# A change to a kernel

A Trainium2 kernel in raw Bass. Each change is traced through the code before it is run; then its result is given, and at the end why.

## The inputs

From the reference program:

~~~python
kernel_name = 'mk_adj_preln_d2_adj_r2_fd6dc4'
~~~

The reference program's inputs, by name, type and shape:

~~~text
x: float32 [8, 1024, 256]
adj: int32 [8, 1024, 1024]
L0_gnn_attn_w: float32 [3, 512]
L0_gnn_attn_b: float32 [3]
L0_gnn_W1: float32 [3, 256, 1024]
L0_gnn_b1: float32 [3, 1024]
L0_gnn_W2: float32 [3, 1024, 256]
L0_gnn_b2: float32 [3, 256]
L0_gnn_g1: float32 [3, 256]
L0_gnn_beta1: float32 [3, 256]
L0_gnn_g2: float32 [3, 256]
L0_gnn_beta2: float32 [3, 256]
L1_gnn_W: float32 [256, 256]
L1_gnn_a: float32 [512, 1]
~~~

## The kernel

This version passes the check below. Parts that the changes do not touch are left out, as marked.

~~~python
import math
from contextlib import ExitStack
import concourse.bass as bass
from concourse import mybir
P = 128
BATCH, N, D = 8, 1024, 256
LAYERS, FF = 3, 1024
NT = N // P
KD = D // P
FT = FF // P
HALF = N // 2
HT = NT // 2
# ... lines 13 to 16 left out
NF = 2 * FT
LAG = 2
GRING = 3
ORDER = [(0, 0), (1, 0), (0, 1), (1, 1), (0, 2), (2, 0), (0, 3), (1, 2), (2, 1), (3, 0), (1, 3), (2, 2),
         (3, 1), (4, 0), (2, 3), (3, 2), (4, 1), (5, 0), (3, 3), (4, 2), (5, 1), (6, 0), (4, 3), (5, 2),
         (7, 0), (6, 1), (7, 1), (6, 2), (7, 2), (5, 3), (6, 3), (7, 3)]
STEPS = len(ORDER)
# ... lines 24 to 29 stand in the diff
END = 24
FREE_FB = {0, 7, 30, 31}
TAIL = {30, 31}
def is_gat(k):
    return ORDER[k][1] == LAYERS
def ffn_index(k):
    return sum(not is_gat(i) for i in range(k))
def bank_uses(k):
    return sum(8 if is_gat(i) else 12 for i in range(k))
def variant(q):
    return "tail" if q in TAIL else "late" if q in LATE else "very late" if q in VERY_LATE else "ahead" if q in AHEAD else "early"
HALF_CARRY = {0, 7, 30, 31}
RB_CARRY = {0, 30, 31}
CARRY = {0} | {k for k in range(1, STEPS) if is_gat(k - 1) or k in VERY_LATE}
# ... lines 44 to 58 stand in the diff
UNITS_FE = {11: (0, 1), 12: (2,), 13: (3,), 14: (4, 5), 15: (6,), 16: (7,), 17: (8,), 18: (9, 10), 19: (11,),
            20: (12,), 21: (13, 14), 22: (15,)}
UNITS_FL = {12: (0, 1), 13: (2,), 14: (3,), 15: (4, 5), 16: (6,), 17: (7,), 18: (8, 9), 19: (10,),
# ... lines 62 to 68 stand in the diff
MAX_TB = {3: (0, 1, 2, 3), 4: (4, 5), 5: (6, 7)}
SHIFT_TB = {4: (0, 1), 5: (2, 3), 6: (4, 5), 7: (6, 7)}
UNITS_TB = {6: (0, 1), 7: (2, 3), END: (4, 5, 6, 7, 8, 9, 10, 11)}
MAX_F8 = {5: (0, 1), 6: (2, 3), 7: (4, 5), 8: (6,), 9: (7,)}
MAX_G6 = {2: (0,), 3: (1, 2, 3), 4: (4,), 5: (5, 6), 6: (7,)}
SHIFT_G6 = {4: (0, 1), 5: (2, 3), END: (4, 5, 6, 7)}
UNITS_G6 = {7: (0, 1), END: (2, 3, 4, 5, 6, 7)}
MAX_GL = {4: (0, 1), 5: (2, 3), 6: (4, 5), 7: (6, 7)}
# ... lines 77 to 89 stand in the diff
    q = k + 1
    if q >= STEPS:
        return dict(col=None, ct=None, s1=None, sj=None, row={}, units={}, shift={})
    v = variant(q)
    if q == 30:
        return dict(col=None, ct=0, s1=1, sj=1, row=MAX_TA, units=UNITS_TA, shift=SHIFT_TA)
    if q == 31:
        return dict(col=1, ct=2, s1=4, sj=3, row=MAX_TB, units=UNITS_TB, shift=SHIFT_TB)
    if q == 8:
        return dict(col=None, ct=1, s1=3, sj=5, r2=4, row=MAX_F8, units=UNITS_FE, shift=SHIFT_F8)
# ... lines 100 to 106 stand in the diff
        if is_gat(k) and k in GAT_AT:
            return dict(col=None, ct=0, s1=1, sj=2, row=MAX_GX, units=UNITS_GE, shift=SHIFT_GE)
        if is_gat(k):
            return dict(col=None, ct=0, s1=2, sj=3, row=MAX_GE, units=UNITS_GE, shift=SHIFT_GE)
        if k in CARRY:
            return dict(col=None, ct=0, s1=1, sj=3, row=MAX_FD, units=UNITS_FE, shift=SHIFT_FE)
        if q + 1 in AHEAD:
            return dict(col=None, ct=0, s1=1, sj=2, row=MAX_FC, units=UNITS_FC, shift=SHIFT_FC)
        return dict(col=None, ct=0, s1=1, sj=2, row=MAX_FE, units=UNITS_FE, shift=SHIFT_FE)
    if v == "late":
        return dict(col=3, ct=4, s1=5, sj=6, row=MAX_FL, units=UNITS_FL, shift=SHIFT_FL)
    if k in GAT_FFN_LATE:
        return dict(col=15, ct=16, s1=17, sj=18, row=MAX_FG, units=UNITS_FG, shift=SHIFT_FG)
    if not is_gat(k):
        return dict(col=None, ct=12, s1=13, sj=14, row=MAX_FV, units=UNITS_FV, shift=SHIFT_FV)
    return dict(col=END, ct=END, s1=END, sj=END, row={END: ALL8}, units={END: TO12}, shift={END: ALL8})
def carried(k):
# ... lines 124 to 130 stand in the diff
        return {1: (8, 9, 10, 11), 2: (12, 13), 3: (14, 15)}
    if k - 1 in GAT_FFN_LATE:
        return {0: (8, 9, 10, 11), 1: (12, 13), 2: (14, 15)}
    return {0: (12, 13), 1: (14, 15)}
def three_banks(q):
    return q > 0 and q not in CARRY and not is_gat(q - 1) and q - 1 not in GAT_AT
def score_bank(q, u):
    if q in RB_CARRY:
# ... lines 139 to 146 stand in the diff
def same_bank(q, u):
    return max((v for v in range(u) if score_bank(q, v) == score_bank(q, u)), default=None)
def build(nc, x, adj, attn_w, attn_b, W1, b1, W2, b2, g1, beta1, g2, beta2, gatW, gata, out):
    f32, f16, bf16, i32 = mybir.dt.float32, mybir.dt.float16, mybir.dt.bfloat16, mybir.dt.int32
    ALU, ACT = mybir.AluOpType, mybir.ActivationFunctionType
    x_v = x.rearrange("b (t p) d -> b p t d", p=P)
# ... lines 153 to 157 left out
    with ctx:
# ... lines 159 to 196 left out
        s1 = sb("s1", [P, NT])
# ... lines 198 to 220 left out
        v2, vn, va = (hTf[:, i * 4 * D:(i + 1) * 4 * D].bitcast(f32).rearrange("p (r d) -> p r d", r=2)
# ... lines 222 to 254 left out
        BANK = {"TH": THf, "TP": TPf, "R0": RB[:, 0:HALF], "R1": RB[:, HALF:N]}
# ... lines 256 to 297 left out
        exp_done = sem("exp_done")
# ... lines 299 to 302 left out
        elu_exp = sem("elu_exp")
        elu_max = sem("elu_max")
# ... lines 305 to 323 left out
        x_done = sem("x_done")
# ... lines 325 to 331 left out
        elu_sum = sem("elu_sum")
# ... lines 333 to 343 left out
        def layer(k):
            return ORDER[k][1]
# ... lines 346 to 354 left out
        def slot(k):
            return ORDER[k][0] % 3
        def fi(k):
            return ffn_index(k)
        def next_of(k):
            g, l = ORDER[k]
# ... lines 361 to 365 left out
        def _(sp):
            def load_x(g):
                if g > 0:
                    sp.wait_ge(nm_done, 8 * (g - 1) + 1)
                for h in range(2):
                    sp.dma_start(xx[:, g % 3, HT * h:HT * (h + 1), 0:D],
                                 x_v[g][:, HT * h:HT * (h + 1), :]).then_inc(x0_ready, 16)
# ... lines 373 to 437 left out
            def step(k):
                g, l = ORDER[k]
# ... lines 440 to 445 left out
                if k in GAT_AT:
# ... lines 447 to 451 left out
                    elif gg == 6:
# ... lines 453 to 485 left out
                else:
                    later = [i for i in range(k + 1, STEPS) if not is_gat(i)]
                    if later:
# ... lines 489 to 491 left out
                        if layer(k) != ln:
# ... lines 493 to 495 left out
                            sp.wait_ge(f2_done, HT * fi(k) + HT)
# ... lines 497 to 503 left out
        def _(pool):
# ... lines 505 to 526 left out
            def ln_rstd(kind, i, j):
# ... lines 528 to 530 left out
                pool.tensor_scalar(ve[:, kind, c], mv[:, kind, c, 1], 1.0, EPS,
                                   op0=ALU.mult, op1=ALU.add).then_inc(eps_done[kind], 1)
                pool.tensor_scalar(ng[:, kind, c], mv[:, kind, c, 0], -1.0, 0.0,
                                   op0=ALU.mult, op1=ALU.add).then_inc(eps_done[kind], 1)
# ... lines 535 to 540 left out
            def affine(kind, k, t):
# ... lines 542 to 545 left out
                if t == 0:
                    pool.wait_ge(s, 32 * (fi(k) + 1))
                    if kind == LN2 and layer(k) == LAYERS - 1:
                        pool.tensor_scalar(gb[:, 1, :], gb[:, 1, :], 1.0, -1.0, op0=ALU.mult, op1=ALU.add)\
                            .then_inc(less_one, 1)
                        pool.wait_ge(less_one, ORDER[k][0] + 1)
# ... lines 552 to 557 left out
                pool.tensor_tensor(out=o, in0=v, in1=gb[:, 1, :], op=ALU.add).then_inc(aff_done[kind], 1)
# ... lines 559 to 561 left out
                pool.tensor_tensor(out=d, in0=d, in1=notib[:, :], op=ALU.mult).then_inc(dfix_done, 1)
            def x1_add(g, t):
                if t == 0:
                    pool.wait_ge(x1_ready, 16 * (g + 1))
                pool.wait_ge(aff_done[1], 8 * fi(STEP_OF[(g, 2)]) + t + 1)
                v = x1_of(g)[:, t, :]
                pool.tensor_tensor(out=v, in0=v, in1=xx[:, g % 3, t, 0:D], op=ALU.add).then_inc(x1_done, 1)
# ... lines 569 to 577 stand in the diff
                ln_rstd(LN2, fi(k), 2)
                ln_rstd(LN2, fi(k), 3)
                for t in range(HT, NT):
                    affine(LN2, k, t)
            def ffn_step(k):
                i = fi(k)
                raw, gat = RAW_AT.get(k), GAT_AT.get(k)
                def x1_pair(j):
                    if gat is not None:
# ... lines 587 to 590 left out
                low_first = not (k + 1 in VERY_LATE and raw is not None)
# ... lines 592 to 597 left out
                else:
# ... lines 599 to 602 left out
                    if k in GAT_FFN_LATE:
# ... lines 604 to 607 left out
                early = k + 1 not in VERY_LATE
                for n in range(NF):
                    if n == 11:
                        ln_rstd(LN2, i, 0)
                    if raw is not None and early and n in (1, 3, 5, 7):
# ... lines 613 to 617 left out
                    if n == 1:
                        if early:
# ... lines 620 to 622 left out
                        if k in GAT_FFN_LATE:
                            ln_rstd(LNG, gat, 2)
                            ln_rstd(LNG, gat, 3)
                    if raw is not None and early:
# ... lines 627 to 629 left out
                    if gat is not None and early and n in (1, 3, 5, 7):
# ... lines 631 to 636 left out
                    if n == (9 if k in GAT_FFN_LATE else 5) and k in SUM_AT:
# ... lines 638 to 642 left out
            def gat_step(k):
                g = ORDER[k][0]
                gat = GAT_AT.get(k)
                if gat is not None:
# ... lines 647 to 649 left out
                    for t in range(HT):
# ... lines 651 to 675 left out
            def node_sum(g):
                acc = csum[:, g % 2, :]
                v = xx[:, g % 3, :, 0:D]
                for t in range(1, NT):
# ... lines 680 to 683 left out
                    pool.tensor_tensor(out=acc, in0=v[:, 0, :] if t == 1 else acc, in1=v[:, t, :],
                                       op=ALU.add).then_inc(part_done, 1)
            def biases():
# ... lines 687 to 689 left out
                pool.tensor_tensor(out=b2f, in0=b2f, in1=bef, op=ALU.add).then_inc(bb_done, 1)
            def gat_weight():
                gwf = hTf[:, 0:1024].bitcast(f32)
                gwh, gwl = (gw[:, i, :, :].rearrange("p k d -> p (k d)") for i in range(2))
                pool.tensor_scalar(gwf, gwf, W_SCALE, 0.0, op0=ALU.mult, op1=ALU.add).then_inc(gw_step, 1)
# ... lines 695 to 711 left out
        def _(act):
            def normalise(kind, k, t):
# ... lines 714 to 717 left out
                elif kind == LNR:
# ... lines 719 to 729 left out
            def ht_high(k, j):
# ... lines 731 to 733 left out
                if j == 0 and k > 0 and is_gat(k - 1):
                    act.wait_ge(o_ready, 8 * (ORDER[k - 1][0] + 1))
# ... lines 736 to 750 left out
            def exps(q, u):
                h, jt = divmod(u, NT)
                act.wait_ge(x_done, 16 * q + u + 1)
                v = pw[:, jt, h * HALF:(h + 1) * HALF]
                act.activation(v, v, ACT.Exp, bias=sj2[:, q % 2, jt:jt + 1]).then_inc(exp_done, 1)
            def r2_copy(q):
                act.wait_ge(row1_done, q + 1)
                if q > 0:
                    act.wait_ge(x_done, 16 * q)
# ... lines 760 to 765 left out
            def shifted_mask(q, it):
                act.wait_ge(cc_done, 2 * q + it // HT + 1)
# ... lines 768 to 776 left out
            def elu(g, t):
                act.wait_ge(elu_min, 8 * g + t + 1)
                act.activation(vn[:, t % 2, :], vn[:, t % 2, :], ACT.Exp).then_inc(elu_exp, 1)
                act.activation(va[:, t % 2, :], v2[:, t % 2, :], ACT.Relu, scale=rden[:, t:t + 1])\
                   .then_inc(elu_max, 1)
# ... lines 782 to 794 left out
            def opening(k):
                tabs = prep_tables(k)
                low = k > 0 and not is_gat(k - 1)
                first = NT if k in CARRY else NT + 2
                kept = [u for us in carried(k).values() for u in us] if is_gat(k) or k in HALF_CARRY else []
                for u in range(NT, 2 * NT):
                    if low and u in range(first, first + 4):
                        normalise(LN2, k - 1, u - first + HT)
                    if u not in kept:
                        exps(k, u)
                    if u == NT + 6 and tabs["s1"] == 1 and k not in CARRY and not is_gat(k):
                        r2_copy(k + 1)
            def shifts(k, at):
                for it in prep_tables(k)["shift"].get(at, ()):
                    shifted_mask(k + 1, it)
            def closing(k):
                if k + 1 < STEPS:
                    tabs = prep_tables(k)
                    if tabs["s1"] == END:
                        r2_copy(k + 1)
                    if k in GAT_FFN_LATE:
                        for u in range(NT):
                            exps(k + 1, u)
                        shifts(k, END)
                        return
                    if k + 1 in HALF_CARRY:
                        for u in range(2 if k == 29 else 0, NT):
                            exps(k + 1, u)
                        shifts(k, END)
                        return
                    shifts(k, END)
                    done = [u for at, us in tabs["units"].items() if is_gat(k) and at < NT for u in us]
                    for u in range(len(done), NT):
                        exps(k + 1, u)
            def ffn_step(k):
                tabs = prep_tables(k)
                raw, gat = RAW_AT.get(k), GAT_AT.get(k)
                early = k + 1 not in VERY_LATE
                opening(k)
                for t in range(NT):
                    if k in HALF_CARRY:
                        for u in carried(k).get(t, ()):
                            exps(k, u)
                    if raw is not None and k + 1 in VERY_LATE and t % 2 == 1:
# ... lines 839 to 845 left out
                    if tabs.get("r2", tabs["s1"]) == t and (t > 1 or k in CARRY):
                        r2_copy(k + 1)
                    shifts(k, t)
                    if t == 7 and k in GAT_FFN_LATE:
                        normalise_pair(LNG, gat, 0)
                for n in range(NF):
                    if n != 2:
                        gelu(k, n)
                    if n == 1:
                        ht_high(k, 2)
                        if k in GAT_FFN_LATE:
# ... lines 857 to 859 left out
                    if k in GAT_FFN_LATE:
# ... lines 861 to 866 left out
                    if n == (4 if k in GAT_FFN_LATE else 3):
                        ht_high(k, 3)
                    if k < 2 and n in (5, 12):
                        piece_high(2 * k + n // 12)
                    if tabs["s1"] == 8 + n:
                        r2_copy(k + 1)
# ... lines 873 to 883 stand in the diff
                            gat_pair(gat, n // 2 - 2)
                        if n in (7, 9, 11, 13):
                            gat_values(gat, (n - 7) // 2)
                    if n == 12:
                        normalise_pair(LN2, k, 0)
                    if n == 14:
                        normalise_pair(LN2, k, 1)
                closing(k)
            def gat_step(k):
                g = ORDER[k][0]
                tabs = prep_tables(k)
                gat = GAT_AT.get(k)
                opening(k)
                if gat is not None:
# ... lines 898 to 912 left out
                    elu(g, 6)
                    gat_values(gat, 1)
                    gat_pair(gat, 2)
                    normalise_pair(LNG, gat, 3)
                    elu(g, 7)
                    exps(k + 1, 0)
# ... lines 919 to 929 stand in the diff
                for t in range(NT):
                    if half and k != 6 and tabs["s1"] < t and tabs["s1"] == t - 1:
                        r2_copy(k + 1)
                    elu(g, t)
                    for u in carried(k).get(t, ()):
                        exps(k, u)
                    if k == 6 and t == 2:
                        r2_copy(k + 1)
                    if not half and tabs["s1"] == t:
                        r2_copy(k + 1)
                    shifts(k, t)
                    if not half:
                        for u in tabs["units"].get(t, ()):
                            exps(k + 1, u)
# ... lines 944 to 954 left out
            for it in range(HT):
                shifted_mask(0, it)
            for u in range(NT):
                exps(0, u)
            for it in range(HT, NT):
# ... lines 960 to 966 left out
        def _(dve):
            col_count = [0]
            def statistics(kind, i, tiles, src):
                for t in tiles:
# ... lines 971 to 973 left out
                for t in tiles:
                    dve.wait_ge(bs_done[kind], 8 * i + t + 1)
                    dve.bn_aggr(mv[:, kind, t, :], st[:, kind, t % 2, :]).then_inc(st_done[kind], 1)
            def residual1(k, t):
# ... lines 978 to 984 left out
                dve.scalar_tensor_tensor(out=xc[:, k % 2, t, :], in0=o[:, 0:D], scalar=rden[:, t:t + 1],
                                         in1=xx[:, slot(k), t, 0:D], op0=ALU.mult, op1=ALU.add)\
# ... lines 987 to 989 left out
            def residual2(k, t):
                i = fi(k)
                dve.wait_ge(f2_done, HT * i + t // 2 + 1)
                dve.wait_ge(aff_done[0], 8 * i + t + 1)
                v = xc[:, k % 2, t, :]
                o = OB[(t % HT) // 2][:, (t % 2) * D:(t % 2 + 1) * D]
                ins = dve.scalar_tensor_tensor(out=v, in0=o, scalar=1.0 / W_SCALE, in1=v, op0=ALU.mult,
                                               op1=ALU.add)
# ... lines 998 to 1002 left out
            def scores(q, t):
                g, l = ORDER[q]
                src = xx[:, g % 3, t, 0:D]
                if l == 0:
                    dve.wait_ge(norm_done[LNR], 8 * g + t + 1)
                elif l == LAYERS:
                    dve.wait_ge(wv_done, 4 * g + t // 2 + 1)
                else:
                    dve.wait_ge(aff_done[1], 8 * fi(STEP_OF[(g, l - 1)]) + t + 1)
                n = scores_made[0]
                scores_made[0] += 1
                if n > 0:
                    dve.wait_ge(si_done, n)
                dve.tensor_tensor_reduce(out=junk[:, 0, :], in0=src, in1=aw[:, l, 0, :], scale=1.0,
                                         scalar=0.0, op0=ALU.mult, op1=ALU.add,
                                         accum_out=sc[:, q % 4, 1, t:t + 1]).then_inc(si_done, 1)
                if n > 0:
                    dve.wait_ge(sc_done, n)
                dve.tensor_tensor_reduce(out=junk[:, 1, :], in0=src, in1=aw[:, l, 1, :], scale=1.0,
                                         scalar=0.0, op0=ALU.mult, op1=ALU.add,
                                         accum_out=sc[:, q % 4, 0, t:t + 1]).then_inc(sc_done, 1)
            scores_made = [0]
            def col(ins):
# ... lines 1026 to 1028 left out
            def columns(q):
# ... lines 1030 to 1032 left out
                n = col(dve.tensor_copy(c3[:, :, 0, :], v))
                dve.wait_ge(col_step, n)
                n = col(dve.tensor_tensor(out=cr[:, :, :], in0=v, in1=c3[:, :, 0, :], op=ALU.subtract))
                dve.wait_ge(col_step, n)
                n = col(dve.tensor_copy(c3[:, :, 1, :], cr[:, :, :]))
# ... lines 1038 to 1043 left out
            def constants(q):
# ... lines 1045 to 1047 left out
                if l < LAYERS:
                    ins = dve.tensor_scalar(s1[:, :], sc[:, q % 4, 1, :], ab[:, l:l + 1], None, ALU.add)
                else:
                    ins = dve.tensor_copy(s1[:, :], sc[:, q % 4, 1, :])
                dve.wait_ge(col_step, col(ins))
            def row_max(q, t):
                g, l = ORDER[q]
# ... lines 1055 to 1063 left out
                dve.tensor_tensor_reduce(out=mj[:, n % 2, :], in0=row_bank(q)[:, :], in1=nm[:, g % 3, t, :],
                                         scale=1.0, scalar=-3e38, op0=ALU.add, op1=ALU.max,
                                         accum_out=M[:, t:t + 1]).then_inc(max_done, 1)
            def shift_columns(q, h):
                c = slice(HT * h, HT * (h + 1))
                dve.wait_ge(max_done, 8 * q + HT * (h + 1))
                if layer(q) == LAYERS:
                    dve.tensor_scalar(ef[:, ORDER[q][0] % 2, c], M[:, c], NOEDGE / 2, None, ALU.is_lt)
                n = col(dve.tensor_tensor(out=um[:, 0, c], in0=s1[:, c], in1=M[:, c], op=ALU.add))
                dve.wait_ge(col_step, n)
                n = col(dve.scalar_tensor_tensor(out=um[:, 1, c], in0=um[:, 0, c], scalar=SLOPE,
                                                 in1=um[:, 0, c], op0=ALU.mult, op1=ALU.max))
                dve.wait_ge(col_step, n)
                dve.tensor_tensor(out=cc[:, c], in0=s1[:, c], in1=um[:, 1, c], op=ALU.subtract)\
                   .then_inc(cc_done, 1)
            def score(q, u):
                h, jt = divmod(u, NT)
# ... lines 1081 to 1083 left out
                dve.scalar_tensor_tensor(out=pw[:, jt, half], in0=r2s[:, half],
                                         scalar=sj8[:, q % 2, jt:jt + 1],
                                         in1=b,
                                         op0=ALU.max, op1=ALU.add).then_inc(x_done, 1)
# ... lines 1088 to 1092 left out
            def g_low(k, n):
                i = NF * fi(k) + n
                dve.wait_ge(ghi_done, i + 1)
                dve.tensor_tensor(out=gT[:, i % GRING, 1, :], in0=FB[i % 2][:, :], in1=gT[:, i % GRING, 0, :],
                                  op=ALU.subtract).then_inc(glo_odd if n % 2 else glo_even, 1)
# ... lines 1098 to 1113 left out
            def gat_edges(g):
                dve.wait_ge(dg_ready, 16 * (g + 1))
                dve.tensor_scalar(dgm[:, :], dgi[:, :], 0.0, NOEDGE, ALU.is_equal, ALU.mult)\
                   .then_inc(dg_step, 1)
                dve.wait_ge(dg_step, 9 * g + 1)
                for t in range(NT):
                    d = nm[:, g % 3, t, t * P:(t + 1) * P]
                    dve.scalar_tensor_tensor(out=d, in0=ident[:, :], scalar=dgm[:, t:t + 1], in1=d,
                                             op0=ALU.mult, op1=ALU.add).then_inc(dg_step, 1)
# ... lines 1123 to 1130 left out
            def elu_a(k, t):
                g = ORDER[k][0]
# ... lines 1133 to 1140 left out
                dve.scalar_tensor_tensor(out=den[:, t:t + 1], in0=e, scalar=float(N), in1=o[:, D:D + 1],
                                         op0=ALU.mult, op1=ALU.add).then_inc(den_done, 1)
                dve.scalar_tensor_tensor(out=v2[:, t % 2, :], in0=csum[:, g % 2, :], scalar=e,
                                         in1=o[:, 0:D], op0=ALU.mult, op1=ALU.add)\
                   .then_inc(ob_free, 1)
                dve.wait_ge(den_done, n)
                dve.reciprocal(rden[:, t:t + 1], den[:, t:t + 1]).then_inc(rden_done, 1)
                dve.wait_ge(rden_done, 8 * k + t + 1)
# ... lines 1149 to 1154 stand in the diff
                               nm2[:, 6144:8192].bitcast(f16))
                if i % 2 == 0:
                    for kd in range(KD):
                        c = slice(kd * FF, (kd + 1) * FF)
                        ins = dve.scalar_tensor_tensor(out=lo[:, c], in0=raw[:, c], scalar=g1s[:, 1 + i // 2, kd:kd + 1],
                                                       in1=hi[:, c], op0=ALU.mult, op1=ALU.subtract)
                else:
                    ins = dve.scalar_tensor_tensor(out=lo, in0=raw, scalar=W_SCALE, in1=hi, op0=ALU.mult,
                                                   op1=ALU.subtract)
                ins.then_inc(piece_lo, 1)
            def mask_rows(q, tiles):
                for t in tiles:
                    row_max(q, t)
                    if t % HT == HT - 1:
                        shift_columns(q, t // HT)
            def tile_scores(k, at):
                if k == 0 or is_gat(k - 1) or next_of(k - 1) is None:
                    return
# ... lines 1173 to 1181 stand in the diff
                    scores(next_of(k - 1), t)
            def prepare(k, at):
                tabs = prep_tables(k)
                tile_scores(k, at)
                if tabs["col"] == at:
                    columns(k + 1)
                if tabs["ct"] == at:
                    cT_copy(k + 1)
                    constants(k + 1)
                mask_rows(k + 1, tabs["row"].get(at, ()))
            def early_columns(k):
                if k + 2 < STEPS and (variant(k + 2) == "early" or k + 2 == 30):
                    columns(k + 2)
            def finish(k):
                tabs = prep_tables(k)
                q = k + 1
                if q >= STEPS:
                    return
                if tabs["col"] == END:
                    columns(q)
                    cT_copy(q)
                    constants(q)
                mask_rows(q, tabs["row"].get(END, ()))
                for u in tabs["units"].get(END, ()):
                    score(q, u)
            def unit_scores(k, at):
                for u in prep_tables(k)["units"].get(at - 1, ()):
                    score(k + 1, u)
            def ffn_step(k):
                raw, gat = RAW_AT.get(k), GAT_AT.get(k)
                nxt = next_of(k)
                early = k + 1 not in VERY_LATE
                for t in range(NT):
                    if t in (4, 6):
                        ht_low(k, t // 2 - 2)
                    if t == 7:
                        prepare(k, 7)
                        g_low(k, 0)
                    residual1(k, t)
                    if t < 7:
                        prepare(k, t)
                    for u in carried(k).get(t, ()):
                        score(k, u)
                    if raw is not None and not early:
                        if t % 2 == 0:
                            raw_statistics(raw, t // 2)
                        edges(raw, t)
                    if k == 0 and t in (3, 5, 6):
# ... lines 1230 to 1238 stand in the diff
                    if k in GAT_FFN_LATE:
                        if n == 0:
                            gat_statistics(gat, 2)
                            gat_statistics(gat, 3)
                        if n in (1, 5):
                            ht_low(k, 2 + n // 5)
                        if n in (1, 2, 3, 5):
                            gat_low(gat, (1, 2, 3, 5).index(n))
                        if n == 6:
                            gat_edges(gat)
                        if n in (4, 5, 6, 7):
                            j = (4, 5, 6, 7).index(n)
                            scores(GAT_STEP[gat], 2 * j)
# ... lines 1252 to 1270 stand in the diff
                    if n == 14 and k in SUM_AT and k not in GAT_FFN_LATE:
                        gat_sum(SUM_AT[k])
                    if n == 10:
                        statistics2(k, 0)
                    if n == 11:
                        statistics2(k, 1)
                    if raw is not None:
                        if not early:
                            if n < 4:
                                scores(RAW_STEP[raw], 2 * n)
                                scores(RAW_STEP[raw], 2 * n + 1)
                            if n == 3:
                                columns(k + 1)
                        else:
# ... lines 1285 to 1287 left out
                                edges(raw, n - 1)
                                edges(raw, n)
                            if n >= 8:
                                scores(RAW_STEP[raw], n - 8)
                    if gat is not None and early:
                        if n in (0, 2, 4, 6):
# ... lines 1294 to 1307 stand in the diff
                if k in GAT_FFN_LATE:
                    unit_scores(k, END)
                for t in range(HT, NT):
                    residual2(k, t)
                if k not in GAT_FFN_LATE:
                    unit_scores(k, END)
                statistics2(k, 2)
                statistics2(k, 3)
                if k in GAT_FFN_LATE:
                    gat_sum(gat)
                early_columns(k)
                finish(k)
                if k + 2 in AHEAD:
                    mask_rows(k + 2, MAX_AHEAD[END])
                elif nxt is not None and k + 3 not in AHEAD:
                    if k in GAT_FFN_LATE:
                        scores(nxt, 0)
                        scores(nxt, 1)
                    scores(nxt, 2)
                    scores(nxt, 3)
            def gat_step(k):
                gat = GAT_AT.get(k)
                for t in range(NT):
# ... lines 1331 to 1336 stand in the diff
                    if early_units:
                        for u in carried(k).get(t, ()):
                            score(k, u)
                    if k == 30 and t < 2:
                        scores(31, 4 + 2 * t)
                        scores(31, 5 + 2 * t)
                    prepare(k, t)
                    if not early_units:
                        for u in carried(k).get(t, ()):
                            score(k, u)
                    for u in prep_tables(k)["units"].get(t, ()):
                        score(k + 1, u)
                    if k == 29 and t == 3:
# ... lines 1350 to 1358 stand in the diff
                if k == 6:
                    finish(k)
                    tile_scores(k, END)
                    early_columns(k)
                    return
                early_columns(k)
                finish(k)
# ... lines 1366 to 1376 left out
            def bias_sum(l):
                dve.wait_ge(bw_done, l + 1)
                dve.tensor_tensor(out=b1c[:, l, :], in0=TPf[:, 0:FT], in1=b1c[:, l, :], op=ALU.add)\
# ... lines 1380 to 1388 left out
            for j in range(NT // 2):
                scores(0, 2 * j)
                scores(0, 2 * j + 1)
# ... lines 1392 to 1412 left out
        def _(pe):
# ... lines 1414 to 1428 left out
                ins.then_inc(bw_done, 1)
                tp_after.append((b1c_done, l + 1))
            def aggregate(k, t, nodes=range(NT)):
                s = slot(k)
                u = bank_uses(k) + t
                if u >= 2 and nodes[0] == 0:
# ... lines 1435 to 1445 stand in the diff
            def transpose_h(k, j):
                pe.wait_ge(norm_done[LN1], 8 * fi(k) + 2 * j + 2)
                if th_after:
                    pe.wait_ge(*th_after[-1])
                for i in range(2):
                    for d in range(KD):
# ... lines 1452 to 1455 left out
            def hidden(k, n):
                h, f = divmod(n, FT)
                i = NF * fi(k) + n
                if n == 0:
                    if fi(k) == 0:
                        pe.wait_ge(w0_lo, 2)
                    elif weight_loads(k) > 0:
# ... lines 1463 to 1476 left out
            def second(k, n):
                h, f = divmod(n, FT)
                i = NF * fi(k) + n
                for b in range(2):
                    if i in (0, HT) and b == 0:
                        pe.wait_ge(w0_lo, 3 + i // HT)
# ... lines 1483 to 1508 left out
                for t in range(NT):
                    ins = mm(bank[:, t * P:(t + 1) * P], sel[32 * v:32 * v + 32, t, :],
                             cT[32 * v:32 * v + 32, :], True, True)
                ins.then_inc(done, 1)
            def spread_s1(q):
                pe.wait_ge(cT_done, q + 1)
# ... lines 1515 to 1521 stand in the diff
                    pe.wait_ge(cT_done, q + 1)
                    if q > 0:
                        pe.wait_ge(max_done, 8 * q)
                        pe.wait_ge(glo_even, NF // 2 * fi(q))
                        pe.wait_ge(glo_odd, NF // 2 * fi(q))
                else:
                    pe.wait_ge(r2_done, q + 1)
                spread(0, rowj_done, row_bank(q))
            def unit(q, u):
                h, jt = divmod(u, NT)
# ... lines 1532 to 1534 left out
                elif u == 0:
                    pe.wait_ge(max_done, 8 * q + 8)
                if u % NT == 0:
                    pe.wait_ge(nms_done, 8 * q + HT * (h + 1))
                if b == "TH" and th_after:
                    pe.wait_ge(*th_after[-1])
                elif b == "TP":
                    pe.wait_ge(*tp_after[-1])
                elif same_bank(q, u) is not None:
                    pe.wait_ge(x_done, 16 * q + same_bank(q, u) + 1)
                for i in range(HT):
                    ins = mm(BANK[b][:, i * P:(i + 1) * P], nms[:, HT * h + i, jt * P:(jt + 1) * P],
                             identb[:, :], True, True)
                ins.then_inc(mt_done, 1)
                if b == "TH":
                    th_after.append((x_done, 16 * q + u + 1))
                elif b == "TP":
                    tp_after.append((x_done, 16 * q + u + 1))
# ... lines 1553 to 1561 left out
            def gat_product(g, j):
# ... lines 1563 to 1565 left out
                elif j < 2:
                    pe.wait_ge(x_done, 16 * GAT_STEP[0])
# ... lines 1568 to 1580 left out
            def gat_colsum(g):
# ... lines 1582 to 1588 left out
                else:
                    for jt in range(NT):
                        ins = mm(TPf[:, 0:D], onesf[:, :], xx[:, g % 3, jt, 0:D], jt == 0, jt == NT - 1)
                ins.then_inc(cs_done, 1)
                tp_after.append((csc_done, g + 1))
            def prepare(k, at):
                tabs = prep_tables(k)
                if tabs["ct"] == at:
                    transpose_c(k + 1)
                if tabs["s1"] == at:
                    spread_s1(k + 1)
                if tabs["sj"] == at:
                    spread_sj(k + 1)
                for u in tabs["units"].get(at, ()):
                    unit(k + 1, u)
            def ffn_step(k):
                gat = GAT_AT.get(k)
                early = gat is not None and k not in GAT_FFN_LATE
                for t in range(NT):
                    if t == NT - 1:
                        aggregate(k, t, range(HT))
                        hidden(k, 0)
                        hidden(k, 1)
                        aggregate(k, t, range(HT, NT))
                    else:
                        aggregate(k, t)
                    prepare(k, t)
                    for u in carried(k).get(t, ()):
                        unit(k, u)
                    if t in (3, 5, 7):
                        transpose_h(k, t // 2 - 1)
# ... lines 1620 to 1630 stand in the diff
                            gat_product(gat, (2, 3, 4, 5).index(n))
                        if n in (0, 1, 2, 4):
                            gat_transpose(gat, (0, 1, 2, 4).index(n))
                    if n == (3 if k in GAT_FFN_LATE else 2):
                        transpose_h(k, 3)
                    if k < 2 and n == 6:
                        bias_product(1 + k)
                    if early and n in (6, 8, 10, 12):
                        gat_product(gat, (n - 6) // 2)
                    if early and n in (3, 5, 7, 9):
                        gat_transpose(gat, (n - 3) // 2)
                    if k in SUM_AT and n == (14 if k in GAT_FFN_LATE else 13):
# ... lines 1643 to 1646 left out
                prepare(k, END)
            def gat_step(k):
                gat = GAT_AT.get(k)
                for t in range(NT):
                    aggregate(k, t)
                    if k != 30 or t != 2:
                        prepare(k, t)
                    for u in carried(k).get(t, ()):
                        unit(k, u)
                    if k == 30 and t == 2:
                        prepare(k, t)
                    if gat is not None:
                        if t >= 5:
                            gat_product(gat, t - 5)
                        if t >= 4:
                            gat_transpose(gat, t - 4)
                    if k == 29 and t == 2:
# ... lines 1664 to 1672 stand in the diff
            n = LAYERS * (FT + 2 * KD)
            pe.wait_ge(rows_ready, 16 * 3)
            pe.transpose(THf[:, 0:n], st1[0:n, 1920:2048], ident[0:n, 0:n]).then_inc(wct_done, 1)
            th_after.append((wc_done, 1))
            transpose_c(0)
            pe.wait_ge(sel_done, 1)
            spread_sj(0)
            spread_s1(0)
# ... lines 1681 to 1706 left out
~~~

## The check

Each version is built for the chip and then run in the instruction-level simulator with its race detector on. The run must end, and the outputs must be finite and agree with the reference within bounds. A version can fail by a data race, a semaphore race, a deadlock, NaN or inf, wrong values, a read of memory that it has not written, or a refusal by the build. The simulator fills memory that was never written with NaN and refuses most reads of bytes that still belong to an earlier tile.

## Change 1, to the kernel above

~~~diff
--- before.py
+++ after.py
@@ -24,6 +24,7 @@
 STEP_OF = {gl: k for k, gl in enumerate(ORDER)}
 RAW_AT = {0: 1, 3: 2, 7: 3, 11: 4, 15: 5, 19: 6, 23: 7}
 GAT_AT = {5: 0, 8: 1, 12: 2, 16: 3, 20: 4, 24: 5, 28: 6, 29: 7}
+ELU_DVE = {29}
 LATE = {2, 3, 4, 26, 27, 28}
 VERY_LATE = {1, 6, 24}
 AHEAD = {11, 15, 19, 23}
@@ -44,15 +45,14 @@
 GAT_FFN_LATE = {5}
 SUM_AT = {k if k in GAT_FFN_LATE else k + 1: g for k, g in GAT_AT.items() if g < 7}
 MAX_FE = {2: (0,), 3: (1,), 4: (2,), 5: (3,), 6: (4,), 7: (5,), 8: (6,), 9: (7,)}
-MAX_FC = {2: (0,), 3: (1,), 4: (2,), 5: (3,), 6: (4,), 7: (5, 6), 8: (7,)}
+MAX_FC = {2: (0,), 3: (1,), 4: (2,), 5: (3,), 6: (4, 5), 7: (6,), 8: (7,)}
 MAX_GX = {2: (0, 1), 3: (2, 3), 4: (4, 5), 5: (6, 7)}
 MAX_FD = {3: (0, 1), 4: (2,), 5: (3, 4), 6: (5,), 7: (6, 7)}
 MAX_FL = {7: (0, 1), 8: (2, 3), 9: (4,), 10: (5, 6), 11: (7,)}
 MAX_FV = {15: (0, 1), 16: (2, 3), 17: (4, 5), 18: (6, 7)}
 MAX_FG = {19: (0, 1), 20: (2, 3), 21: (4, 5), 22: (6, 7)}
 MAX_GE = {3: (0,), 4: (1, 2), 5: (3, 4), 6: (5, 6), 7: (7,)}
-MAX_AHEAD = {21: (0,), 22: (1, 2), 23: (3,), END: (4, 5)}
-MAX_GA = {0: (6,), 1: (7,)}
+MAX_AHEAD = {20: (0,), 21: (1, 2), 22: (3,), 23: (4, 5), END: (6, 7)}
 ALL8 = tuple(range(NT))
 ALL16 = tuple(range(2 * NT))
 TO12 = tuple(range(12))
@@ -62,7 +62,7 @@
             20: (11,), 21: (12, 13), 22: (14,), 23: (15,)}
 UNITS_FV = {19: (0, 1), 20: (2, 3), 21: (4, 5), 22: (6, 7), 23: (8, 9), END: (10, 11)}
 UNITS_FG = {23: (0, 1), END: (2, 3, 4, 5, 6, 7)}
-UNITS_FC = {11: (0, 1), 12: (2, 3), 13: (4, 5), 14: (6, 7), 15: (8, 9), 16: (10, 11), 17: (12, 13, 14, 15)}
+UNITS_FC = {10: (0, 1), 11: (2, 3), 12: (4, 5), 13: (6, 7), 14: (8, 9), 15: (10, 11, 12), 16: (13, 14, 15)}
 MAX_TA = {1: (0,), 2: (1, 2), 3: (3, 4), 4: (5,), 5: (6,), 6: (7,)}
 SHIFT_TA = {4: (0, 1), 5: (2, 3), END: (4, 5, 6, 7)}
 UNITS_TA = {6: (0, 1), 7: (2, 3), END: (4, 5, 6, 7)}
@@ -77,13 +77,13 @@
 UNITS_GL = {END: TO12}
 SHIFT_GL = {6: (0, 1), 7: (2, 3), END: (4, 5, 6, 7)}
 UNITS_GE = {END: TO12}
-UNITS_GA = {4: (0, 1), 5: (2, 3), 6: (4, 5), 7: (6, 7), END: (8, 9, 10, 11)}
+UNITS_GA = {3: (0, 1), 4: (2, 3), 5: (4, 5), 6: (6, 7), END: (8, 9, 10, 11)}
 SHIFT_FE = {6: (0, 1), 7: (2,), 10: (3,), 11: (4,), 12: (5,), 13: (6,), 14: (7,)}
 SHIFT_F8 = {7: (0,), 8: (1,), 9: (2,), 10: (3,), 12: (4, 5), 13: (6, 7)}
 SHIFT_FL = {10: (0, 1), 11: (2, 3), 13: (4,), 14: (5,), 15: (6,), 16: (7,)}
 SHIFT_FV = {18: (0, 1), 19: (2, 3), 20: (4, 5), 21: (6, 7)}
 SHIFT_FG = {21: (0, 1), 22: (2, 3), END: (4, 5, 6, 7)}
-SHIFT_FC = {6: (0, 1), 7: (2,), 10: (3,), 11: (4,), 12: (5,), 13: (6,), 14: (7,)}
+SHIFT_FC = {6: (0, 1), 7: (2,), 9: (3,), 10: (4,), 11: (5,), 12: (6,), 13: (7,)}
 SHIFT_GE = {6: (0, 1), 7: (2, 3), END: (4, 5, 6, 7)}
 SHIFT_GA = {0: (0, 1), 1: (2, 3), 2: (4, 5), 3: (6, 7)}
 def prep_tables(k):
@@ -100,7 +100,7 @@
     if q == 7:
         return dict(col=None, ct=0, s1=1, sj=1, row=MAX_G6, units=UNITS_G6, shift=SHIFT_G6)
     if v == "ahead":
-        return dict(col=None, ct=None, s1=None, sj=None, row=MAX_GA, units=UNITS_GA, shift=SHIFT_GA)
+        return dict(col=None, ct=None, s1=None, sj=None, row={}, units=UNITS_GA, shift=SHIFT_GA)
     if v == "early":
         if is_gat(k - 1) and k - 1 in GAT_AT:
             return dict(col=None, ct=1, s1=2, sj=3, row=MAX_GL, units=UNITS_GL, shift=SHIFT_GL)
@@ -124,7 +124,7 @@
     if k not in CARRY:
         return {}
     if k == 30:
-        return {1: (8, 9, 10, 11), 2: (12, 13, 14, 15)}
+        return {1: (8, 9, 10, 11), 2: (12, 13, 14), 3: (15,)}
     if k == 31:
         return {0: (12, 13, 14, 15)}
     if k in HALF_CARRY:
@@ -139,8 +139,10 @@
         if q == 30 and u > 11:
             return ("TH", "R1", "R0", "TH")[u - 12]
         return ("TH", "TP")[u % 2] if u in (8, 9, 12, 13) else ("R0", "R1")[u % 2]
-    if q in CARRY and u in (8, 9, 12, 13, 14, 15):
+    if q in CARRY and u in (8, 9, 12, 14, 15):
         return ("TH", "TP")[u % 2]
+    if q in CARRY and u == 13:
+        return "R0"
     if three_banks(q):
         return ("R0", "R1", "TH")[u % 3]
     return ("R0", "R1")[u % 2]
@@ -569,9 +571,10 @@
             def final(g, t):
                 n = 8 * g + t + 1
                 v = x1_of(g)[:, t, :]
-                pool.wait_ge(elu_exp, n)
-                pool.tensor_tensor(out=v, in0=v, in1=vn[:, t % 2, :], op=ALU.add).then_inc(elu_sum, 1)
-                pool.wait_ge(elu_max, n)
+                if k not in ELU_DVE:
+                    pool.wait_ge(elu_exp, n)
+                    pool.tensor_tensor(out=v, in0=v, in1=vn[:, t % 2, :], op=ALU.add).then_inc(elu_sum, 1)
+                    pool.wait_ge(elu_max, n)
                 pool.wait_ge(elu_sum, n)
                 pool.tensor_tensor(out=v, in0=v, in1=va[:, t % 2, :], op=ALU.add).then_inc(o_ready, 1)
             def tail(k):
@@ -873,11 +876,11 @@
                     shifts(k, 8 + n)
                     if raw is not None and early and n in (5, 7, 8, 9):
                         normalise_pair(LNR, raw, (5, 7, 8, 9).index(n))
-                    if k + 2 in AHEAD and n == 12:
+                    if k + 2 in AHEAD and n == 11:
                         r2_copy(k + 2)
                     if gat is not None and early:
-                        if n in (2, 4, 6, 8):
-                            if n == 2:
+                        if n in (3, 4, 6, 8):
+                            if n == 3:
                                 act.wait_ge(max_done, 8 * (k + 1) + 8)
                             normalise_pair(LNG, gat, n // 2 - 1)
                         if n in (4, 6, 8, 10):
@@ -919,11 +922,9 @@
                     exps(k + 1, 1)
                     gat_values(gat, 2)
                     gat_pair(gat, 3)
-                    exps(k + 1, 2)
-                    exps(k + 1, 3)
+                    for u in range(2, NT):
+                        exps(k + 1, u)
                     gat_values(gat, 3)
-                    for u in range(4, NT):
-                        exps(k + 1, u)
                     shifts(k, END)
                     return
                 half = k + 1 in HALF_CARRY
@@ -1149,6 +1150,12 @@
                 dve.wait_ge(ob_free, bank_uses(k) + t + 1)
                 dve.tensor_scalar(vn[:, t % 2, :], v2[:, t % 2, :], rden[:, t:t + 1], 0.0, ALU.mult,
                                   ALU.min).then_inc(elu_min, 1)
+            def elu_b(k, t):
+                n = 8 * ORDER[k][0] + t + 1
+                dve.wait_ge(elu_exp, n)
+                dve.wait_ge(elu_max, n)
+                dve.tensor_tensor(out=va[:, t % 2, :], in0=vn[:, t % 2, :], in1=va[:, t % 2, :], op=ALU.add)\
+                   .then_inc(elu_sum, 1)
             def piece_low(i):
                 dve.wait_ge(piece_hi, i + 1)
                 raw, hi, lo = (nm2[:, 0:4096].bitcast(f32), nm2[:, 4096:6144].bitcast(f16),
@@ -1173,9 +1180,11 @@
                 if k == 6:
                     tiles = {END: (4, 5, 6, 7)}.get(at, ())
                 elif is_gat(k) and k + 1 in AHEAD:
-                    tiles = {0: (0, 1), 1: (2, 3), 2: (4, 5), 3: (6, 7)}.get(at, ())
+                    tiles = {0: (0,), 1: (1,), 2: (2, 3), 3: (4,), 4: (5,), 5: (6,), 6: (7,)}.get(at, ())
                 elif k + 1 in LATE:
                     tiles = {2: (4, 5), 3: (6, 7)}.get(at, ())
+                elif k + 2 in AHEAD:
+                    tiles = {0: (0, 1), 1: (2, 3), 2: (4,), 3: (5,), 4: (6,), 5: (7,)}.get(at, ())
                 else:
                     tiles = {2: (4,), 3: (5,), 4: (6,), 5: (7,)}.get(at, ())
                 for t in tiles:
@@ -1230,9 +1239,11 @@
                         w0_low((3, 5, 6).index(t))
                     if k in GAT_FFN_LATE and t in (5, 6):
                         gat_statistics(gat, t - 5)
+                    if gat is not None and early and t == 4:
+                        gat_edges(gat)
                 g_low(k, 1)
                 for n in range(NF):
-                    if n > 1:
+                    if n > 1 and (n > 2 or k in GAT_FFN_LATE):
                         g_low(k, n)
                     if k == 0 and n == 1:
                         w0_low(3)
@@ -1252,19 +1263,21 @@
                             scores(GAT_STEP[gat], 2 * j + 1)
                     if n in (1, 4) and k not in GAT_FFN_LATE:
                         ht_low(k, 2 + n // 4)
+                    if n == 1 and k not in GAT_FFN_LATE:
+                        g_low(k, 2)
                     if k < 2 and n == 7:
                         bias_sum(1 + k)
                     if k < 2 and n in (7, 14):
                         piece_low(2 * k + n // 14)
+                    unit_scores(k, 8 + n)
                     if n == 8:
                         for t in range(HT):
                             residual2(k, t)
-                    unit_scores(k, 8 + n)
                     prepare(k, 8 + n)
                     if k + 2 in AHEAD:
-                        if n == 8:
+                        if n == 7:
                             columns(k + 2)
-                        if n == 10:
+                        if n == 9:
                             cT_copy(k + 2)
                             constants(k + 2)
                         mask_rows(k + 2, MAX_AHEAD.get(8 + n, ()))
@@ -1294,14 +1307,10 @@
                             gat_statistics(gat, n // 2)
                         if n in (5, 7, 9, 11):
                             gat_low(gat, (n - 5) // 2)
-                        if n == 3:
-                            gat_edges(gat)
                         if n == 13 and gat == 6:
                             gat_edges(7)
                         if n >= 8:
                             scores(GAT_STEP[gat], n - 8)
-                    if k + 2 in AHEAD and n in (1, 3, 5, 7):
-                        scores(k + 2, n // 2)
                     if nxt is not None and n >= 14 and k + 2 not in AHEAD and k + 3 not in AHEAD \
                             and k not in GAT_FFN_LATE:
                         scores(nxt, n - 14)
@@ -1331,6 +1340,8 @@
                     if gat is not None and t >= 5:
                         gat_low(gat, t - 5)
                     elu_a(k, t)
+                    if k in ELU_DVE and t >= 1:
+                        elu_b(k, t - 1)
                     if gat is not None and t in (1, 2, 4, 5):
                         gat_statistics(gat, (1, 2, 4, 5).index(t))
                     early_units = (k == 6 and t == 2) or (k in HALF_CARRY and (t != 2 or k == 30))
@@ -1350,9 +1361,11 @@
                         gat_sum(6)
                     if k == 30 and t == 6:
                         gat_sum(7)
+                if k in ELU_DVE:
+                    elu_b(k, NT - 1)
                 if gat is not None:
+                    finish(k)
                     gat_low(gat, 3)
-                    finish(k)
                     for t in range(HT):
                         scores(GAT_STEP[gat], t)
                     return
@@ -1435,11 +1448,9 @@
                     pe.wait_ge(ob_free, u - 1)
                 o = OB[t % 2]
                 rows = slice(t * P, (t + 1) * P)
-                if t == HT:
-                    pe.wait_ge(exp_done, 16 * k + 2 * NT)
                 for jt in nodes:
-                    if t == 0:
-                        pe.wait_ge(exp_done, 16 * k + jt + 1)
+                    if t % HT == 0:
+                        pe.wait_ge(exp_done, 16 * k + NT * (t // HT) + jt + 1)
                     ins = mm(o[:, 0:D + 1], pw[:, jt, rows], xx[:, s, jt, 0:D + 1], jt == 0, jt == NT - 1)
                 if nodes[-1] == NT - 1:
                     ins.then_inc(agg_done, 1)
@@ -1515,7 +1526,7 @@
                 if q == GAT_STEP[0]:
                     pe.wait_ge(wv_done, 4)
                 if q > 0:
-                    pe.wait_ge(x_done, 16 * q - (4 if q - 1 in CARRY and q - 1 not in RB_CARRY else 0))
+                    pe.wait_ge(x_done, 16 * q - (2 if q - 1 in CARRY and q - 1 not in RB_CARRY else 0))
                 spread(1, row1_done, RB)
             def spread_sj(q):
                 if q in FREE_FB:
@@ -1620,11 +1631,11 @@
                 for n in range(NF):
                     prepare(k, 8 + n)
                     if k + 2 in AHEAD:
-                        if n == 9:
+                        if n == 8:
                             transpose_c(k + 2)
+                        if n == 10:
+                            spread_s1(k + 2)
                         if n == 11:
-                            spread_s1(k + 2)
-                        if n == 12:
                             spread_sj(k + 2)
                     if k in GAT_FFN_LATE:
                         if n in (2, 3, 4, 5):
@@ -1664,9 +1675,9 @@
                         gat_colsum(6)
                     if k == 30 and t == 5:
                         gat_colsum(7)
+                prepare(k, END)
                 if gat is not None:
                     gat_product(gat, 3)
-                prepare(k, END)
             pe.wait_ge(const_ready, 15)
             pe.wait_ge(zero_done, 2)
             st1 = xc[:, 1, :, :].rearrange("p t d -> p (t d)")
~~~

### Trace

1. The diff, hunk by hunk.
- `ELU_DVE = {29}` is a new set.
- `MAX_FC` and `MAX_AHEAD` move row maxima earlier. `MAX_GA` goes, and the "ahead" table gets `row={}`.
- `UNITS_FC`, `UNITS_GA` and `SHIFT_FC` move one place earlier.
- `carried(30)` moves unit 15 from tile 2 to tile 3.
- `score_bank`: for q in CARRY, unit 13 moves from TP to R0.
- Pool `final`: for step 29 the first add and its two waits are skipped.
- Scalar: `r2_copy(k + 2)` moves to n 11, the LNG pair to n 3, and the `exps` in the step-29 branch are regrouped.
- Vector: adds `elu_b` on `va`, `vn`, `elu_sum`. Moves `tile_scores`, `gat_edges`, `g_low(k, 2)`, `unit_scores`, `columns(k + 2)`, `cT_copy`, and swaps `finish` with `gat_low`.
- PE `aggregate`: `exp_done` waits become per node for t = 4 as well.
- PE `spread_s1`: the subtrahend on `x_done` goes from 4 to 2.
- PE: `transpose_c`, `spread_s1`, `spread_sj` of k+2 move one n earlier, and `prepare(k, END)` goes before `gat_product(gat, 3)`.

2. Tables. `MAX_AHEAD` now covers (0), (1,2), (3), (4,5), (6,7), which is all eight row maxima. With `MAX_GA` gone, no maximum is lost or doubled. `UNITS_FC` lists 0 to 15 once each. `UNITS_GA` lists 0 to 11 once, and carried units 12 to 15 complete the step. `SHIFT_FC` lists 0 to 7 once. `MAX_FC` lists 0 to 7 once. These counts agree.

3. Order inside "ahead", at k with k+2 in AHEAD (k = 9, 13, 17, 21). Vector calls `columns` at n = 7 and `cT_copy` at n = 9. PE calls `transpose_c` at n = 8, `spread_s1` at n = 10 and `spread_sj` at n = 11. Scalar's `r2_copy` sits at n = 11, and the first maximum is at 8 + n = 20, so n = 12. The producer chain keeps its order. The scores for q = k+2 formerly issued at n 1 to 7 as tiles 0 to 3 are now taken in `tile_scores` of the intervening step: its `elif k + 2 in AHEAD` branch lists tiles 0 to 7 through `scores(next_of(k - 1), t)`. At k = 9, `next_of(8)` belongs to graph 2, layer 2, which is step 11, so tiles 0 to 7 are scored in tiles 0 to 5 of step 9. That precedes `columns(11)` at n = 7, and no printed call still scores step 11 a second time.

4. Pool `final(g, t)` reads a name `k` that is not a parameter. Does a binding exist? It is a sibling of `tail(k)` in the Pool function, so a binding outside `final`, such as a loop variable of that function, has to supply it. Those lines are left out. This stays open and nothing is guessed from it.

5. `elu_b` at step 29, g = 5. For t = 0, n = 41. It waits `elu_exp >= 41` and `elu_max >= 41`, then writes `va[:, 0, :]`. Pool waits `elu_sum >= 41` before reading `va`. Vector calls `elu_b(k, t - 1)` after `elu_a(k, t)`, and tile 7 is handled after the loop, so there are eight increments, 41 to 48. Each operand is f32 in SBUF. The reuse guard of `va` lies in the left-out part of `elu_a`. The printed lines show no conflict.

6. Bank of unit 13. For q in CARRY outside RB_CARRY, unit 10 is R0, 11 is R1, 12 is TH and 13 is now R0. `same_bank(q, 13)` is 10, so `pe.wait_ge(x_done, 16 * q + 11)` orders the overwrite after Vector's read of unit 10. The next writer of R0 is `spread_s1(q + 1)`, which writes all of `RB`. It must therefore wait until unit 13 has been read, which is `x_done` = 16q + 14 in terms of that q. The new subtrahend 2 gives exactly this. The data hazard is closed by the wait. What remains is whether the wait can be met where it stands in the PE stream.

7. Ordinary FFN step in CARRY, for example k = 15. `carried` gives `{0: (12, 13), 1: (14, 15)}`. PE at t = 0 issues units 12 and 13. At t = 1, `prepare(15, 1)` with `s1=1` waits `x_done >= 16*16 - 2` = 254, which is unit 13 of step 15 (240 + 14). Its matmuls are already issued, and Vector scores it at t = 0. The wait is met.

8. Other members of CARRY need the same test. CARRY includes the VERY_LATE set {1, 6, 24}. For k = 6: `is_gat(6)` holds, 6 is not in HALF_CARRY, and `k - 1 in GAT_FFN_LATE` holds (5). So `carried(6)` is `{0: (8, 9, 10, 11), 1: (12, 13), 2: (14, 15)}`. `prep_tables(6)` has q = 7 and returns `ct=0, s1=1, sj=1`. The units done ahead in step 5 come from `UNITS_FG`: 0 to 7 only.

9. PE `gat_step(6)` by hand.
- t = 0: `aggregate`, then `prepare(6, 0)` (`transpose_c(7)`), then units 8 to 11.
- t = 1: `aggregate`, then `if k != 30 or t != 2: prepare(k, t)`, which calls `spread_s1(7)`. Its q > 0 branch has q - 1 = 6, in CARRY and not in RB_CARRY, so PE waits `x_done >= 16*7 - 2` = 110.
- Only after that comes `for u in carried(k).get(t, ())`: units 12 and 13.

`x_done` for step 6 unit u is 96 + u + 1. Unit 11 gives 108, unit 12 gives 109 and unit 13 gives 110. The old wait was 112 - 4 = 108, met by the units issued at t = 0. The new wait needs units 12 and 13, whose matmuls stand behind it on the same queue.

10. Can anything else raise `x_done` to 110? The only printed increment is in Vector's `score`. Vector at k = 6 scores 12 and 13 at t = 1 from what PE's `unit` produces (`mt_done`). Its wait line in `score` is left out, but even in a reading without that wait the result would be a read of a bank not yet written. PE issues no later unit before the stalled wait, so `mt_done` cannot advance, and the matmuls that would release Vector never issue. Units of step 7 cannot stand in, because they come later on both queues. The cycle is PE waiting on `x_done`, Vector waiting on unit 12 from PE.

11. k = 24 takes the ordinary table, with 12 and 13 at t = 0, and k = 1 has s1 = 5, so both close. k = 30 and 31 are in RB_CARRY, where the subtrahend is 0. PE issues step 30's units 12 to 14 at t = 2 and 15 at t = 3, and `spread_s1(31)` is at s1 = 4, after them. Only k = 6 fails.

12. Remaining places. In `aggregate`, for t = 4 the last wait is 16k + 8 + 8 = 16k + 16, the same total as before, so later tiles stay covered. `gat_edges` at t = 4 of the FFN tile loop depends on the `dg_ready` load, whose issue is partly left out. `unit_scores` before `residual2` at n = 8 only reorders work on Vector.

13. Weighing. The hang at step 6 follows on every schedule if Vector's left-out wait in `score` is on `mt_done`, since the wait for 110 and the matmuls of units 12 and 13 are in PE program order. The unbound-`k` question in step 4 is only possible. No race seen comes earlier. The forecast is a deadlock: PE stuck in `spread_s1(7)` at `x_done >= 110`.

Verdict before the run: it deadlocks (chance of passing: 3 in 100).

### Result

The version deadlocked.

~~~text
DeadlockException: Deadlock detected!
simulate(): machine quiescent with 30 timeline(s) still parked — deadlock:
  core 0 I-12123: parked on SemWait { wait: SyncWait { sync_type: semaphore, id: 135, ant_name: Some("mt_done"), wait_mode: sem_ge_imm, wait_value: Some(109), wait_reg: None }, receive_overhead_ns: 7 }
  core 0 I-1590: parked on SemWait { wait: SyncWait { sync_type: semaphore, id: 154, ant_name: Some("elu_exp"), wait_mode: sem_ge_imm, wait_value: Some(3), wait_reg: None }, receive_overhead_ns: 35 }
  core 0 I-191: parked on SemWait { wait: SyncWait { sync_type: semaphore, id: 210, ant_name: Some("o_ready"), wait_mode: sem_ge_imm, wait_value: Some(3), wait_reg: None }, receive_overhead_ns: 0 }
  core 0 I-22870: parked on SemWait { wait: SyncWait { sync_type: semaphore, id: 181, ant_name: Some("x_done"), wait_mode: sem_ge_imm, wait_value: Some(110), wait_reg: None }, receive_overhead_ns: 29 }
[cut]
~~~

## Trying a fix

Steps 9 and 10 of the trace found this fault: PE is parked on `x_done` 110 in `spread_s1(7)`, ahead of units 12 and 13. The `mt_done` 109 wait belongs to another stream, by its count Vector's `score(6, 12)`. The message is cut. PE must issue both units first.

~~~diff
--- before.py
+++ after.py
@@ -1661,9 +1661,9 @@
                 for t in range(NT):
                     aggregate(k, t)
-                    if k != 30 or t != 2:
+                    if (k, t) not in ((6, 1), (30, 2)):
                         prepare(k, t)
                     for u in carried(k).get(t, ()):
                         unit(k, u)
-                    if k == 30 and t == 2:
+                    if (k, t) in ((6, 1), (30, 2)):
                         prepare(k, t)
                     if gat is not None:
~~~

At step 6, tile 1, PE now issues units 12 and 13 before `spread_s1(7)`. Vector's `prepare(6, 1)` does nothing, so it scores both, `x_done` reaches 110, and R0 has been read before RB is overwritten. Counts and banks stay as they are. Units 14 and 15 still follow the wait. The risk is a later fault that the hang hid, in the moved AHEAD work or the early `gat_edges`, whose guards are partly left out. Chance of passing: 80 in 100.

The patched version passed the check.

The run confirms that step 6 ends and that the later moves it hid raise nothing in the check; the patched version was not run on a chip. The patch cures the fault and keeps R0 and the subtrahend 2. `spread_s1(7)` and `spread_sj(7)` now stand behind units 12 and 13 on PE's queue. No hunk was tested alone.

## Why change 1 failed

The rule is that a semaphore wait can be met only if the work that feeds its count stands ahead of it, or does not depend on it. It comes from the code's own issue order and counts. Before the change, unit 13 used TP, so R0 and R1 were last used by units 10 and 11. At step 6 the subtrahend 4 asked only for units up to 11, and `carried(6)` issues the last four of those at tile 0. A chip would hang too: the Trainium skill's page "Debugging Trainium Hangs" names unsatisfiable semaphore waits as a cause.

The trace in hindsight. Steps 8 to 10 decided it. Step 3 has one false phrase: tiles 0 to 7 "are now taken in `tile_scores` of the intervening step". For step 11 the intervening step is 10, and the calls stand in step 9 itself, as the step's own example then says. Step 11 says "Only k = 6 fails" without testing k = 7, also in CARRY and outside RB_CARRY. It closes, because its carried table, `{1: (8, 9, 10, 11), 2: (12, 13), 3: (14, 15)}`, issues unit 13 at t = 2, and `s1=3` puts the wait, `x_done >= 126` (112 + 14), at t = 3. Step 4's open doubt about `k` in `final` is settled: the patched version keeps that line and runs. Step 10 left Vector's wait unseen; the message shows a wait on `mt_done`. Step 5's reuse guard for `va` and step 12's `dg_ready` load rested on left-out lines; the patched version keeps both changes and passes.

To carry over. When a semaphore threshold is raised for a whole set of steps because a buffer's last user moved later, go through every member of the set and check that the producers of the new count are issued ahead of the wait, or do not depend on anything that stands behind it, above all where a step has its own table.
